# A change to a kernel

A Trainium2 kernel in raw Bass. Each change is traced through the code before it is run; then its result is given, and at the end why.

## The inputs

From the reference program:

~~~python
kernel_name = 'mk_decoder_postln_d2_seqx_r4_91c077'
~~~

The reference program's inputs, by name, type and shape:

~~~text
x: float32 [8, 256, 512]
ctx_2048: float32 [8, 256, 512]
mask_BxSxS2_ff0: float32 [8, 256, 256]
L0_attn_Wq: float32 [512, 2048]
L0_attn_Wk: float32 [512, 1024]
L0_attn_Wv: float32 [512, 1024]
L0_attn_Wg: float32 [512, 8]
L0_attn_Wc: float32 [2048, 512]
L0_attn_bc: float32 [512]
L0_ffn_w_router: float32 [512, 128]
L0_ffn_w_gate: float32 [512, 2048]
L0_ffn_w_up: float32 [512, 2048]
L0_ffn_w_down: float32 [256, 512]
L0_ffn_amplitudes: float32 [128, 8, 2]
L0_ffn_expert_scale: float32 [128]
L0_ffn_shared_w_gate: float32 [512, 512]
L0_ffn_shared_w_up: float32 [512, 512]
L0_ffn_shared_w_down: float32 [512, 512]
L1_attn_Wq: float32 [512, 512]
L1_attn_Wk: float32 [128, 512]
L1_attn_Wv: float32 [128, 512]
L1_attn_memory: float32 [128, 128]
L1_attn_memory_norm: float32 [128, 1]
L1_attn_memory_weight: float32 [1]
L1_xattn_wq: float32 [512, 512]
L1_xattn_bq: float32 [512]
L1_xattn_wk: float32 [512, 512]
L1_xattn_bk: float32 [512]
L1_xattn_wv: float32 [512, 512]
L1_xattn_bv: float32 [512]
L1_xattn_wo: float32 [512, 512]
L1_xattn_bo: float32 [512]
L1_ffn_router_w: float32 [8, 512]
L1_ffn_down_w: float32 [8, 16, 512]
L1_ffn_up_w: float32 [8, 512, 16]
~~~

## The kernel

This version passes the check below. Parts that the changes do not touch are left out, as marked.

~~~python
from contextlib import ExitStack
import numpy as np
import concourse.bass as bass
from concourse import mybir
F32 = mybir.dt.float32
F32R = mybir.dt.float32r
BF16 = mybir.dt.bfloat16
I32 = mybir.dt.int32
ALU = mybir.AluOpType
ACTF = mybir.ActivationFunctionType
AX = mybir.AxisListType
NT = 16
NP = 4
KC = 4
MAGIC = 12582912.0
NEG = -1.0e30
class Queue:
    def __init__(self, sem):
        self.sem, self.n, self.ops, self.seen, self.last = sem, 0, [], {}, None
    def wait(self, *tokens):
        for t in tokens:
            if t is None:
                continue
            sem, value = t
            if self.seen.get(sem.name, 0) < value:
                self.seen[sem.name] = value
                self.ops.append(["wait", (sem, value), {}, None])
    def put(self, name, *a, **k):
        self.ops.append([name, a, k, None])
        self.last = self.ops[-1]
    def mark(self):
        if self.last is None:
            return None
        if self.last[3] is None:
            self.n += 1
            self.last[3] = (self.sem, 1, self.n)
        return (self.sem, self.last[3][2])
    def step(self):
        t = self.mark()
        self.wait(t)
        return t
    def replay(self, calls, eng):
        for name, a, k, inc in self.ops:
# ... lines 44 to 47 left out
            if inc is not None:
                i.then_inc(inc[0], inc[1])
class Banks:
    def __init__(self, pe):
# ... lines 52 to 58 stand in the diff
        return b
    def give(self, b, n, *tokens):
        self.clock += 1
        for i in range(b, b + n):
            self.busy[i], self.free[i], self.age[i] = False, tokens, self.clock
def decoder(nc, d, out):
    ctx = ExitStack()
    with ctx:
        sems = [0]
        def sem(name):
            return ctx.enter_context(nc.semaphore(name))
        PE, ACT, DVE, POOL, SP = (Queue(sem(n)) for n in ("s_pe", "s_act", "s_dve", "s_pool", "s_sp"))
        QS = (PE, ACT, DVE, POOL)
        PS = ctx.enter_context(nc.psum_tensor("PS", [128, 8, 512], F32))
        banks = Banks(PE)
        def load(dst, src, after=()):
            SP.wait(*after)
            sems[0] += 1
            s = sem(f"s_d{sems[0]}")
            SP.put("dma", dst, src)
            SP.last[3] = (s, 16, 16)
            return (s, 16)
        def tensor(stack, name, shape, dt=F32):
            return stack.enter_context(nc.sbuf_tensor(name, shape, dt))
        def fence():
            marks = [q.mark() for q in QS]
            for q in (*QS, SP):
                q.wait(*[m for m in marks if m is not None and not (q is not SP and m[0].name == q.sem.name)])
            return marks
        xN = tensor(ctx, "xN", [128, NT, 512])
        soB = tensor(ctx, "soB", [128, 512])
        sw = tensor(ctx, "sw", [128, 4])
        so = tensor(ctx, "so", [128, 4])
        idF = tensor(ctx, "idF", [128, 128])
        onesF = tensor(ctx, "onesF", [128, 128])
        idB = tensor(ctx, "idB", [128, 128], BF16)
        onesel = tensor(ctx, "onesel", [128, 4, 32])
        st = tensor(ctx, "st", [128, 4, 6])
# ... lines 97 to 101 left out
        tx = [None] * NT
# ... lines 103 to 113 left out
        def split(dh, dl, src, *after, lo=None):
# ... lines 115 to 118 left out
            q.wait(th, *after)
            q.put("tensor_tensor", dl, src, dh.bitcast(F32), ALU.subtract)
            return th, q.mark()
        def mm3(o, s, m, first, last, pick_s, pick_m):
            sh, sl = s
            mh, ml = m
            for i, (a, b) in enumerate(((sh, mh), (sh, ml), (sl, mh))):
                PE.put("matmul", o, pick_s(a), pick_m(b), start=first and i == 0, stop=last and i == 2)
        def norm_parts(tiles):
            n = len(tiles)
            def stats():
                for i, t in enumerate(tiles):
                    DVE.wait(tx[t])
# ... lines 132 to 161 left out
        def norm(tiles, *after):
            DVE.wait(*after)
            a, b, c, e = norm_parts(tiles)
            a()
            b()
            c()
            e(DVE)
        def norm_fins(pairs_of):
            parts, last = {}, [None]
            def first(j):
                tiles = pairs_of(j)
                if tiles:
                    parts[j] = norm_parts(tiles)
                    DVE.wait(last[0])
                    parts[j][0]()
            def then(i):
                def f(j):
                    if j in parts:
                        parts[j][i]()
# ... lines 181 to 185 left out
        def add_to_x(t, src, *after):
            DVE.wait(tx[t], *after)
            DVE.put("tensor_tensor", xN[:, t, :], src, xN[:, t, :], ALU.add)
            tx[t] = DVE.mark()
            return tx[t]
        def turn(tiles, kc):
            b = banks.take()
            PE.wait(t_const)
            for i, t in enumerate(tiles):
                PE.wait(tx[t])
                PE.put("transpose", PS[:, b, i * 128:(i + 1) * 128], xN[:, t, kc * 128:(kc + 1) * 128], idF[:, :])
            return b, PE.mark()
        def turn_split(p, tX, XH, XL):
            toks = []
            for kc in range(KC):
                b, t = turn(range(4 * p, 4 * p + 4), kc)
                c = slice(512 * p, 512 * p + 512)
                th, tl = split(XH[:, kc, c], XL[:, kc, c], PS[:, b, :], t)
# ... lines 204 to 210 stand in the diff
            for j in range(J):
                base = 8 * j
                for i, f in enumerate(prep(j)):
                    at(base - 15 + min(i, 6), 5 + i, f)
                for u, o in enumerate((0, 1, 2, 2, 3, 4, 5, 5)):
                    at(base - 8 + o, 0, s1, j, u)
                at(base - 2, 0, rows, j)
# ... lines 218 to 224 stand in the diff
                for _, _, f, a in sorted(acts[slot], key=lambda x: (x[0], x[1])):
                    f(*a)
        keyed, row_room = {}, []
        def sends(key, pairs, *after):
            SP.wait(*after)
            if key not in keyed:
                keyed[key] = [sem("s_k%d" % len(keyed)), 0]
# ... lines 232 to 237 left out
        def add_pool(t, cols, src, *after):
            POOL.wait(tx[t], *after)
            POOL.put("tensor_tensor", xN[:, t, cols], src, xN[:, t, cols], ALU.add)
            tx[t] = POOL.mark()
            return tx[t]
        def turn_batch(j, XH, XL, *after):
            toks = []
            for c in (0, 2):
                b = banks.take()
                PE.wait(t_const, tx[2 * j], tx[2 * j + 1])
# ... lines 248 to 253 left out
                th, tl = split(XH[:, c:c + 2, :], XL[:, c:c + 2, :], PS[:, b, :].rearrange("p (a n) -> p a n", a=2),
# ... lines 255 to 258 left out
        def stack_q(key, z, QH, QL, *after):
            return sends(key, [(z[32 * r:32 * r + 32, :, :].rearrange("r (m i) t -> r i m t", i=4)[:, i, :, :].bitcast(F32),
                                s[32 * i:32 * i + 32, :, :].bitcast(F32))
                               for r, s in enumerate((QH, QH, QL)) for i in range(4)], *after)
        def maxima(key, M, mh, ml, z, t, *after):
# ... lines 264 to 270 left out
            th = ACT.mark()
            DVE.wait(th, *after)
            DVE.put("scalar_tensor_tensor", out=ml[:, :], in0=PS[0:16, b, 0:256], scalar=-1.0, in1=mh[:, :].bitcast(F32),
                    op0=ALU.mult, op1=ALU.subtract)
            tl = DVE.mark()
            banks.give(b, 1, tl)
            r = nc.dram_tensor("rows%d" % len(row_room), (2, 16, 256), F32, kind="Internal").ap()
# ... lines 278 to 280 left out
        def finish32(bd, nT, dT, rc, oN, *after):
# ... lines 282 to 293 left out
            tp = PE.mark()
            DVE.wait(tp, *after)
# ... lines 296 to 298 left out
            banks.give(b1, 1, t)
            for q in (0, 1):
                DVE.put("tensor_tensor", oN[:, q, :, :], PS[:, b + q, :].rearrange("p (h c) -> p h c", h=16),
# ... lines 302 to 383 stand in the diff
            gQK, gV, gC = W("gQK", [128, KC, 384]), W("gV", [128, KC, 256]), W("gC", [128, 2, 512])
            QKH, QKL = W("QKH", [128, KC, 384], F32R), W("QKL", [128, KC, 384], F32R)
            VH, VL = W("VH", [128, KC, 256], F32R), W("VL", [128, KC, 256], F32R)
            CH, CL = W("CH", [128, 2, 512], F32R), W("CL", [128, 2, 512], F32R)
            V = W("V", [128, NT, 2, 130])
            qk = W("qk", [128, 3, 512])
            A = W("A", [128, 2, 3, 128])
            E = W("E", [128, 2, 384])
# ... lines 392 to 400 left out
            xst = [V[:, 0:8, :, :].rearrange("p a b c -> p (a b c)")[:, 0:2048].rearrange("p (k n) -> p k n", k=4),
                   V[:, 8:16, :, :].rearrange("p a b c -> p (a b c)")[:, 0:2048].rearrange("p (k n) -> p k n", k=4)]
            tX = [None] * NP
# ... lines 404 to 433 left out
            for t in range(NT):
                PE.wait(*tX[t // 4])
# ... lines 436 to 453 left out
            DVE.wait(*tX[2], *tX[3])
# ... lines 455 to 688 left out
                def loads():
                    T["V", j] = sends(("cV", z), [(V[z][:, :, :], d["c"][:, 2 * j:2 * j + 2, :])], T.get(("pv", j - 3)))
                    for c in (0, 1):
                        T["kr", c] = sends(("ckr", c), [(kr[c][32 * r:32 * r + 32, :, :],
                                                        d["cS"][:, 8 * c:8 * c + 8, 256 * j:256 * j + 256])
                                                       for r in range(3)], *tkr[c])
# ... lines 695 to 725 left out
            def rows(j):
                T["m", j], T["r", j] = maxima(("cr", 0), M[j % 2], mh, ml, qs[j % 3], T["s", j], T.get(("r", j - 1)),
                                              T.get(("st", j - 3)))
# ... lines 729 to 768 left out
            def fin(j):
                T["f", j] = finish32(T["den"], nT, dT, rc, oN, T["n", j], T.get(("f", j - 1)), T.get(("x", j - 1)))
                for q in (0, 1):
                    T["x", j] = add_pool(2 * j + q, slice(0, 512), oN[:, q, :, :].rearrange("p h c -> p (h c)"), DVE.mark())
# ... lines 773 to 989 left out
        with ExitStack() as ph:
# ... lines 991 to 1012 left out
            zk = nc.dram_tensor("zk", (8, 2, 128, 256), F32, kind="Internal").ap()
# ... lines 1014 to 1123 left out
            def s1(j, u):
# ... lines 1125 to 1131 left out
                DVE.wait(PE.mark(), T.get(("m", j - 2)))
# ... lines 1133 to 1136 left out
            def rows(j):
                T["m", j], T["r", j] = maxima(("ar", 0), M[j % 2], mh, ml,
                                              qs[j % 3][:, :, :, :].rearrange("p h a t -> p (h a) t"), T["s", j],
                                              T.get(("r", j - 1)), T.get(("st", j - 3)))
            def stt(j, u):
# ... lines 1142 to 1150 left out
                ACT.wait(t, T.get(("pt", n - 6)), tw[1])
# ... lines 1152 to 1154 left out
            def pv(j, g):
                b = banks.take()
                n = 8 * j + 4 * g
                PE.wait(T["e", n + 3], T["V", j // 2])
# ... lines 1159 to 1166 left out
                ACT.wait(t, T.get(("f", j - 1)))
# ... lines 1168 to 1170 left out
            def fin(j):
# ... lines 1172 to 1181 left out
                DVE.wait(T["f", j], T.get(("x", j - 1)))
# ... lines 1183 to 1190 left out
                for q in (0, 1):
                    T["x", j] = add_pool(2 * bt + q, slice(256 * mp, 256 * mp + 256),
                                         oN[:, q, :, :, :].rearrange("p a h c -> p (a h c)"), t)
# ... lines 1194 to 1256 stand in the diff
                for c in range(KC):
# ... lines 1258 to 1412 stand in the diff
            wst, ust = W("fst", [128, KC, 136]), W("ust", [128, 512])
            WH, WL = W("fWH", [128, KC, 136], F32R), W("fWL", [128, KC, 136], F32R)
            UH, UL = W("UH", [128, 512], F32R), W("UL", [128, 512], F32R)
# ... lines 1416 to 1422 left out
            tX = [None] * NP
# ... lines 1424 to 1436 left out
            for p in range(NP):
# ... lines 1438 to 1440 left out
                PE.wait(*tw, *tX[p])
# ... lines 1442 to 1488 left out
                ACT.wait(tm)
# ... lines 1490 to 1495 left out
                for i in range(4):
                    b = banks.take()
                    PE.wait(th, tl, *tu_)
# ... lines 1499 to 1504 left out
                SP.wait(DVE.mark())
# ... lines 1506 to 1513 left out
            SP.wait(*[gates[("o", p)] for p in range(NP)])
        block = ctx.enter_context(nc.Block())
        @block.tensor
        def _(e):
            PE.replay({"matmul": e.matmul, "transpose": e.transpose}, e)
        @block.scalar
        def _(e):
            ACT.replay({"activation": e.activation}, e)
        @block.vector
        def _(e):
# ... lines 1524 to 1529 left out
        def _(e):
# ... lines 1531 to 1533 left out
        def _(e):
            SP.replay({"dma": e.dma_start}, e)
def kernel(**inputs):
# ... lines 1537 to 1541 left out
    tiles = lambda m: m.reshape(-1, 128, m.shape[-1]).transpose(1, 0, 2)
    x, c = a["x"].reshape(2048, 512), a["ctx_2048"].reshape(2048, 512)
    wq, wk, wv, wc = (a["L0_attn_" + n] for n in ("Wq", "Wk", "Wv", "Wc"))
    lay = {
# ... lines 1546 to 1551 stand in the diff
        "Wc": _np.stack([tiles(wc[256 * g:256 * g + 256, :]) for g in range(8)]),
        "Wg": tiles(a["L0_attn_Wg"]), "bc": a["L0_attn_bc"],
        "wr": tiles(a["L0_ffn_w_router"]),
        "gu": _np.stack([tiles(_np.concatenate([a["L0_ffn_w_gate"][:, 256 * k:256 * k + 256],
# ... lines 1556 to 1561 left out
        "xwk": tiles(a["L1_xattn_wk"].T), "xwv": tiles(a["L1_xattn_wv"].T),
        "xwq": tiles(a["L1_xattn_wq"]), "xwo": tiles(a["L1_xattn_wo"]),
# ... lines 1564 to 1578 left out
~~~

## The check

Each version is built for the chip and then run in the instruction-level simulator with its race detector on. The run must end, and the outputs must be finite and agree with the reference within bounds. A version can fail by a data race, a semaphore race, a deadlock, NaN or inf, wrong values, a read of memory that it has not written, or a refusal by the build. The simulator fills memory that was never written with NaN and refuses most reads of bytes that still belong to an earlier tile.

## Change 1, to the kernel above

~~~diff
--- before.py
+++ after.py
@@ -52,7 +52,7 @@
         self.pe, self.busy, self.free, self.age, self.clock = pe, [False] * 8, [()] * 8, list(range(-8, 0)), 0
     def take(self, n=1):
         starts = [b for b in range(0, 8, n) if not any(self.busy[b:b + n])]
-        b = min(starts, key=lambda s: max(self.age[s:s + n]))
+        b = min(starts, key=lambda s: (n == 1 and not self.busy[s ^ 1], max(self.age[s:s + n])))
         for i in range(b, b + n):
             self.busy[i] = True
             self.pe.wait(*self.free[i])
@@ -204,7 +204,7 @@
                 banks.give(b, 1, tl)
                 toks += [th, tl]
             tX[p] = toks
-        def drive(J, prep, s1, rows, st, pv, pv_at, fins):
+        def drive(J, prep, s1, rows, st, pv, pv_at, fins, pv_lag=2):
             acts = {}
             def at(slot, order, f, *a):
                 acts.setdefault(slot, []).append((order, len(acts), f, a))
@@ -218,7 +218,7 @@
                 for u in range(8):
                     at(base + u, 1, st, j, u)
                 for g, u in enumerate(pv_at):
-                    at(base + u + 2, 2, pv, j, g)
+                    at(base + u + pv_lag, 2, pv, j, g)
                 for lag, f in fins:
                     at(base + 7 + lag, 4, f, j)
             for slot in sorted(acts):
@@ -302,82 +302,6 @@
                         rc[:, q, :, :].broadcast_to([128, 16, 32]), ALU.mult)
             banks.give(b, 2, DVE.mark())
             return tp
-        def attention(units, mode, sc, Pb, Tb, nmb, mxb, evac):
-            causal = mode == "causal"
-            W = 384 if causal else 512
-            if causal:
-                rows = [(h + 2 * q, h, 0 if q == 0 else 128, 128 if q == 0 else 256) for q in (0, 1) for h in (0, 1)]
-            else:
-                rows = [(2 * a + c, a, 256 * c, 256) for a in (0, 1) for c in (0, 1)]
-            free_p, free_t = [None] * len(Pb), [None] * len(Tb)
-            hist = []
-            group = [None]
-            def scores(u, i):
-                b = banks.take(2)
-                PE.wait(*u["after"])
-                u["scores"](b)
-                t = PE.mark()
-                mx, nm, pb = mxb[i % len(mxb)], nmb[i % len(nmb)], Pb[i % len(Pb)]
-                src = PS[:, b:b + 2, :]
-                DVE.wait(t, free_p[i % len(Pb)])
-                if u.get("mask") is not None:
-                    u["mask"](b, mx)
-                elif causal:
-                    DVE.put("tensor_reduce", mx[:, 0:2], src[:, :, 0:128], AX.X, ALU.max)
-                    DVE.put("tensor_reduce", mx[:, 2:4], src[:, :, 128:384], AX.X, ALU.max)
-                else:
-                    DVE.put("tensor_reduce", mx[:, 0:4], src.rearrange("p a (c k) -> p (a c) k", c=2), AX.X, ALU.max)
-                DVE.step()
-                DVE.put("tensor_scalar", nm[:, :], mx[:, :], -sc, None, ALU.mult)
-                tn = DVE.mark()
-                ACT.wait(tn, free_p[i % len(Pb)])
-                for r, a, c0, w in rows:
-                    ACT.put("activation", pb[:, a, c0:c0 + w], src[:, a, c0:c0 + w], ACTF.Exp,
-                            bias=nm[:, r:r + 1], scale=sc)
-                te = ACT.mark()
-                banks.give(b, 2, te)
-                return te
-            def turns(i, te):
-                pb, tb = Pb[i % len(Pb)], Tb[i % len(Tb)]
-                b = banks.take(2)
-                PE.wait(te)
-                for a in (0, 1):
-                    for c in range(W // 128):
-                        PE.put("transpose", PS[:, b + a, 128 * c:128 * c + 128], pb[:, a, 128 * c:128 * c + 128], idF[:, :])
-                tt = PE.mark()
-                free_p[i % len(Pb)] = tt
-                q = evac(i)
-                q.wait(tt, free_t[i % len(Tb)])
-                if q is ACT:
-                    q.put("activation", tb[:, :, 0:W], PS[:, b:b + 2, 0:W], ACTF.Copy)
-                else:
-                    q.put("tensor_copy", tb[:, :, 0:W], PS[:, b:b + 2, 0:W])
-                tc = q.mark()
-                banks.give(b, 2, tc)
-                return tc
-            def values(u, i, tc):
-                tb = Tb[i % len(Tb)]
-                if u["first"]:
-                    group[0] = banks.take()
-                b = group[0]
-                PE.wait(tc)
-                for a, q, o, blocks in u["values"]:
-                    for n, (c, v) in enumerate(blocks):
-                        PE.put("matmul", PS[:, b, o:o + v.shape[1]], tb[:, a, c:c + 128], v,
-                               start=n == 0, stop=n == len(blocks) - 1)
-                tp = PE.mark()
-                free_t[i % len(Tb)] = tp
-                if u["last"] is not None:
-                    banks.give(b, 1, u["last"](b, tp))
-            n = len(units)
-            te, tc = [None] * n, [None] * n
-            for i in range(n + 2):
-                if i < n:
-                    te[i] = scores(units[i], i)
-                if 1 <= i <= n:
-                    tc[i - 1] = turns(i - 1, te[i - 1])
-                if i >= 2:
-                    values(units[i - 2], i - 2, tc[i - 2])
         with ExitStack() as ph:
             W = lambda name, shape, dt=F32: tensor(ph, name, shape, dt)
             XH, XL = W("aXH", [128, KC, 2048], F32R), W("aXL", [128, KC, 2048], F32R)
@@ -1194,63 +1118,36 @@
             n1, n2, n3, n4 = norm_fins(lambda j: (j - 1, j) if j % 2 else None)
             drive(16, prep, s1, rows, stt, pv, (3, 7), ((3, fin), (5, n1), (6, n2), (7, n3), (7, n4)))
             fence()
-        with ExitStack() as ph:
-            W = lambda name, shape, dt=F32: tensor(ph, name, shape, dt)
-            XH, XL = W("dXH", [128, KC, 2048], F32R), W("dXL", [128, KC, 2048], F32R)
-            wst = [W(f"xst{i}", [128, KC, 512]) for i in range(2)]
-            WKH, WKL = W("WKH", [128, KC, 512], F32R), W("WKL", [128, KC, 512], F32R)
-            WVH, WVL = W("WVH", [128, KC, 512], F32R), W("WVL", [128, KC, 512], F32R)
-            qw, ow = W("qw", [128, KC, 512], BF16), W("ow", [128, KC, 512], BF16)
-            qtmp, qb = W("qtmp", [128, 512]), W("qb", [128, 512], BF16)
-            boB, bvB = W("boB", [128, 512]), W("bvB", [128, 512])
-            bq, bk, bqs = W("bq", [128, 4]), W("bk", [128, 4]), W("bqs", [128, 4])
-            sxa = W("sxa", [128, 4])
-            sr = W("sr", [128, 1])
-            dg = W("dg", [128, 128])
-            sxB = W("sxB", [128, 512])
-            kT, qT = W("xkT", [128, 4, 512]), W("xqT", [128, 4, 512])
-            qxT = W("qxT", [128, KC, 512], BF16)
-            Vc = W("xV", [128, 4, 16, 33])
-            mk = [wst[i][:, 2, :].rearrange("p (a k) -> p a k", a=2) for i in range(2)]
-            Pb = [W(f"xPb{i}", [128, 2, 512]) for i in range(2)]
-            Tb = [wst[i][:, 0:2, :] for i in range(2)]
-            mxb = [W(f"xmx{i}", [128, 4]) for i in range(3)]
-            nmb = [W(f"xnm{i}", [128, 4]) for i in range(3)]
-            oN = W("xoN", [128, 2, 512])
-            rc = W("xrc", [128, 8, 1])
-            tl = {}
-            tl["wk"] = load(wst[0][:, :, :], d["xwk"])
-            tl["wv"] = load(wst[1][:, :, :], d["xwv"])
-            tv4 = [load(t_[:, :], d[n_]) for t_, n_ in ((bq, "bq"), (bk, "bk"))]
-            tv4 += [load(t_[:, :], d[n_].rearrange("(a n) -> a n", a=1).broadcast_to([128, 512]))
-                    for t_, n_ in ((bvB, "bv"), (boB, "bo"))]
-            twk = split(WKH[:, :, :], WKL[:, :, :], wst[0][:, :, :], tl["wk"], lo=POOL)
-            twv = split(WVH[:, :, :], WVL[:, :, :], wst[1][:, :, :], tl["wv"], lo=POOL)
-            tl["wq"] = load(wst[0][:, :, :], d["xwq"], after=twk)
-            tl["wo"] = load(wst[1][:, :, :], d["xwo"], after=twv)
-            POOL.put("memset", Vc[:, :, :, 32:33], 1.0)
-            t_on = POOL.mark()
-            DVE.wait(*tv4)
+        with ExitStack() as both:
+            qw = tensor(both, "qw", [128, KC, 512], BF16)
+            ow = tensor(both, "ow", [128, KC, 512], BF16)
+            boB = tensor(both, "boB", [128, 512])
+            bqs = tensor(both, "bqs", [128, 4])
+            qtmp, qb = tensor(both, "qtmp", [128, 512]), tensor(both, "qb", [128, 512], BF16)
+            sr, dg = tensor(both, "sr", [128, 1]), tensor(both, "dg", [128, 128])
+            zkH = nc.dram_tensor("zkH", (32, 16, 2048), F32, kind="Internal").ap()
+            zkL = nc.dram_tensor("zkL", (32, 16, 2048), F32, kind="Internal").ap()
+            zv = nc.dram_tensor("zv", (128, 16, 512), F32, kind="Internal").ap()
             INV = float(np.float32(1.0 / np.sqrt(32)))
-            DVE.put("tensor_scalar", bqs[:, :], bq[:, :], INV, None, ALU.mult)
-            t_bqs = DVE.mark()
-            tqb = [None]
+            tqb, tqt = [None], [None]
+            T = {}
             def quantise(src, s_out, *after):
                 DVE.wait(*after)
                 DVE.put("tensor_reduce", s_out, src, AX.X, ALU.max, apply_absolute_value=True)
                 DVE.step()
                 DVE.put("tensor_scalar", s_out, s_out, float(np.float32(1.0) / np.float32(127.0)), 1e-8, ALU.mult, ALU.max)
                 DVE.step()
+                DVE.wait(tqt[0])
                 DVE.put("reciprocal", sr[:, :], s_out)
-                DVE.step()
-                DVE.put("tensor_scalar", qtmp[:, :], src, sr[:, 0:1], 127.0, ALU.mult, ALU.min)
-                DVE.step()
-                DVE.put("tensor_scalar", qtmp[:, :], qtmp[:, :], -127.0, MAGIC, ALU.max, ALU.add)
-                DVE.step()
-                DVE.wait(tqb[0])
-                DVE.put("tensor_scalar", qb[:, :], qtmp[:, :], -MAGIC, None, ALU.add)
-                return DVE.mark()
-            def spread(dst_of, t, q=None):
+                POOL.wait(DVE.mark(), *after)
+                POOL.put("tensor_scalar", qtmp[:, :], src, sr[:, 0:1], 127.0, ALU.mult, ALU.min)
+                tqt[0] = POOL.step()
+                POOL.put("tensor_scalar", qtmp[:, :], qtmp[:, :], -127.0, MAGIC, ALU.max, ALU.add)
+                POOL.step()
+                POOL.wait(tqb[0])
+                POOL.put("tensor_scalar", qb[:, :], qtmp[:, :], -MAGIC, None, ALU.add)
+                return POOL.step()
+            def spread(dst_of, t, *after):
                 b = banks.take()
                 PE.wait(t, t_const)
                 ps = PS[:, b, 0:256].bitcast(BF16)
@@ -1258,155 +1155,291 @@
                     PE.put("transpose", ps[:, 128 * c:128 * c + 128], qb[:, 128 * c:128 * c + 128], idB[:, :])
                 tm = PE.mark()
                 tqb[0] = tm
-                ACT.wait(tm)
+                ACT.wait(tm, *after)
                 ACT.put("activation", dst_of, ps.rearrange("p (c n) -> p c n", c=4), ACTF.Copy)
                 t = ACT.mark()
                 banks.give(b, 1, t)
                 return t
-            t_qw = []
-            for w_, src, s_, key in ((qw, wst[0], sw, "wq"), (ow, wst[1], so, "wo")):
+            with ExitStack() as ph:
+                W = lambda name, shape, dt=F32: tensor(ph, name, shape, dt)
+                wst = [W(f"xst{i}", [128, KC, 512]) for i in range(2)]
+                wq = [W(f"xwq{i}", [128, KC, 512]) for i in range(2)]
+                WKH, WKL = W("WKH", [128, KC, 512], F32R), W("WKL", [128, KC, 512], F32R)
+                WVH, WVL = W("WVH", [128, KC, 512], F32R), W("WVL", [128, KC, 512], F32R)
+                XH = [W(f"xXH{i}", [128, KC, 512], F32R) for i in range(2)]
+                XL = [W(f"xXL{i}", [128, KC, 512], F32R) for i in range(2)]
+                KH, KL = W("xKH", [128, 4, 512], F32R), W("xKL", [128, 4, 512], F32R)
+                vs = W("xvs", [128, 2, 512])
+                bvB = W("bvB", [128, 512])
+                bq, bk = W("bq", [128, 4]), W("bk", [128, 4])
+                tk_ = load(wst[0][:, :, :], d["xwk"])
+                tv_ = load(wst[1][:, :, :], d["xwv"])
+                tb = [load(t_[:, :], d[n_]) for t_, n_ in ((bq, "bq"), (bk, "bk"))]
+                tb += [load(t_[:, :], d[n_].rearrange("(a n) -> a n", a=1).broadcast_to([128, 512]))
+                       for t_, n_ in ((bvB, "bv"), (boB, "bo"))]
+                twk = split(WKH[:, :, :], WKL[:, :, :], wst[0][:, :, :], tk_)
+                twv = split(WVH[:, :, :], WVL[:, :, :], wst[1][:, :, :], tv_, lo=POOL)
+                free = [twk, twv]
+                def context(p):
+                    z = p % 2
+                    t = load(wst[z][:, :, :], d["cT"][:, :, 512 * p:512 * p + 512], after=free[z])
+                    ACT.wait(T.get(("xu", p - 2)))
+                    DVE.wait(T.get(("xu", p - 2)))
+                    T["X", p] = free[z] = split(XH[z][:, :, :], XL[z][:, :, :], wst[z][:, :, :], t)
+                context(0)
+                tq_ = [load(wq[0][:, :, :], d["xwq"]), load(wq[1][:, :, :], d["xwo"])]
+                context(1)
+                DVE.wait(*tb)
+                DVE.put("tensor_scalar", bqs[:, :], bq[:, :], INV, None, ALU.mult)
+                t_bqs = DVE.mark()
+                t_qw = []
+                def weight(i):
+                    w_, s_ = ((qw, sw), (ow, so))[i // 4]
+                    o = i % 4
+                    t_qw.append((quantise(wq[i // 4][:, o, :], s_[:, o:o + 1], tq_[i // 4]),
+                                 w_[:, :, 128 * o:128 * o + 128]))
+                n = 0
+                for p in range(NP):
+                    z = p % 2
+                    for m in range(4):
+                        b = banks.take()
+                        PE.wait(*twk, *T["X", p])
+                        for kc in range(KC):
+                            mm3(PS[:, b, :], (WKH, WKL), (XH[z], XL[z]), kc == 0, kc == KC - 1,
+                                lambda a: a[:, kc, 128 * m:128 * m + 128], lambda a: a[:, kc, :])
+                        ACT.wait(PE.mark(), tb[1], T.get(("z", p - 1)))
+                        ACT.put("activation", KH[:, m, :], PS[:, b, :], ACTF.Identity, bias=bk[:, m:m + 1])
+                        th = ACT.mark()
+                        DVE.wait(th, T.get(("z", p - 1)))
+                        DVE.put("scalar_tensor_tensor", out=KL[:, m, :], in0=PS[:, b, :], scalar=bk[:, m:m + 1],
+                                in1=KH[:, m, :].bitcast(F32), op0=ALU.add, op1=ALU.subtract)
+                        tl = DVE.mark()
+                        banks.give(b, 1, tl)
+                    T["z", p] = sends(("zk", p), [(zz.rearrange("r (m i) t -> i r m t", i=4)[i, :, :, 512 * p:512 * p + 512],
+                                                   s[32 * i:32 * i + 32, :, :].bitcast(F32))
+                                                  for zz, s in ((zkH, KH), (zkL, KL)) for i in range(4)], th, tl)
+                    for i in range(4):
+                        b = banks.take()
+                        PE.wait(*twv)
+                        for kc in range(KC):
+                            mm3(PS[:, b, :], (XH[z], XL[z]), (WVH, WVL), kc == 0, kc == KC - 1,
+                                lambda a: a[:, kc, 128 * i:128 * i + 128], lambda a: a[:, kc, :])
+                        DVE.wait(PE.mark(), tb[2], T.get(("v", 4 * p + i - 2)))
+                        DVE.put("tensor_tensor", vs[:, i % 2, :], PS[:, b, :], bvB[:, :], ALU.add)
+                        t = DVE.mark()
+                        banks.give(b, 1, t)
+                        T["v", 4 * p + i] = sends(("zv", i % 2), [(zv[:, 4 * p + i, :], vs[:, i % 2, :])], t)
+                        if i % 2 and n < 8:
+                            if t_qw:
+                                t_qw[-1] = spread(t_qw[-1][1], t_qw[-1][0])
+                            weight(n)
+                            n += 1
+                    T["xu", p] = PE.mark()
+                    if p + 2 < NP:
+                        context(p + 2)
+                t_qw[-1] = spread(t_qw[-1][1], t_qw[-1][0])
+                b = banks.take()
                 for o in range(4):
-                    t = quantise(src[:, o, :], s_[:, o:o + 1], tl[key])
-                    t_qw.append(spread(w_[:, :, 128 * o:128 * o + 128], t))
-            b = banks.take()
-            for o in range(4):
-                DVE.wait(PE.mark())
-                DVE.put("tensor_scalar", dg[:, :], idF[:, :], so[:, o:o + 1], None, ALU.mult)
-                PE.wait(DVE.mark())
-                PE.put("matmul", PS[:, b, 128 * o:128 * o + 128], onesF[:, :], dg[:, :], start=True, stop=True,
-                       skip_group_check=True)
-            DVE.wait(PE.mark())
-            DVE.put("tensor_copy", soB[:, :], PS[:, b, :])
-            banks.give(b, 1, DVE.step())
-            tX = [None] * NP
-            tcs = [twk, twv]
-            for p in range(NP):
-                r = wst[p % 2]
-                t = load(r[:, :, :], d["cT"][:, :, 512 * p:512 * p + 512], after=tcs[p % 2] if p >= 2 else t_qw)
-                if p < 2:
-                    pass
-                tX[p] = list(split(XH[:, :, 512 * p:512 * p + 512], XL[:, :, 512 * p:512 * p + 512], r[:, :, :], t))
-                tcs[p % 2] = tX[p]
-            tu, tmk = None, [None, None]
-            t_all = [t for q in tX for t in q]
-            for q in (ACT, DVE, SP):
-                q.wait(*t_all)
-            for p in range(NP):
-                c = slice(512 * p, 512 * p + 512)
-                tk = []
-                for m in range(4):
-                    b = banks.take()
-                    PE.wait(*twk, *tX[p])
-                    for kc in range(KC):
-                        mm3(PS[:, b, :], (WKH, WKL), (XH, XL), kc == 0, kc == KC - 1,
-                            lambda a: a[:, kc, 128 * m:128 * m + 128], lambda a: a[:, kc, c])
-                    ACT.wait(PE.mark(), tu, *tv4)
-                    ACT.put("activation", kT[:, m, :], PS[:, b, :], ACTF.Identity, bias=bk[:, m:m + 1])
-                    tk.append(ACT.mark())
-                    banks.give(b, 1, tk[-1])
-                for i in range(4):
-                    b = banks.take()
-                    PE.wait(*twv)
-                    for kc in range(KC):
-                        mm3(PS[:, b, :], (XH, XL), (WVH, WVL), kc == 0, kc == KC - 1,
-                            lambda a: a[:, kc, 512 * p + 128 * i:512 * p + 128 * i + 128], lambda a: a[:, kc, :])
-                    DVE.wait(PE.mark(), tu, t_on)
-                    DVE.put("tensor_tensor", Vc[:, i, :, 0:32], PS[:, b, :].rearrange("p (h c) -> p h c", h=16),
-                            bvB[:, :].rearrange("p (h c) -> p h c", h=16), ALU.add)
-                    tk.append(DVE.mark())
-                    banks.give(b, 1, tk[-1])
-                tqx = []
-                bs = banks.take()
-                for i in range(4):
-                    t = quantise(xN[:, 4 * p + i, :], sxa[:, i:i + 1], tx[4 * p + i])
-                    ACT.wait(tu)
-                    tqx.append(spread(qxT[:, :, 128 * i:128 * i + 128], t))
                     DVE.wait(PE.mark())
-                    DVE.put("tensor_scalar", dg[:, :], idF[:, :], sxa[:, i:i + 1], None, ALU.mult)
+                    DVE.put("tensor_scalar", dg[:, :], idF[:, :], so[:, o:o + 1], None, ALU.mult)
                     PE.wait(DVE.mark())
-                    PE.put("matmul", PS[:, bs, 128 * i:128 * i + 128], onesF[:, :], dg[:, :], start=True, stop=True,
+                    PE.put("matmul", PS[:, b, 128 * o:128 * o + 128], onesF[:, :], dg[:, :], start=True, stop=True,
                            skip_group_check=True)
                 DVE.wait(PE.mark())
-                DVE.put("tensor_copy", sxB[:, :], PS[:, bs, :])
-                banks.give(bs, 1, DVE.step())
-                for m in range(4):
-                    b = banks.take()
-                    PE.wait(*tqx, *t_qw)
-                    for kc in range(KC):
-                        PE.put("matmul", PS[:, b, :], qw[:, kc, 128 * m:128 * m + 128], qxT[:, kc, :],
-                               start=kc == 0, stop=kc == KC - 1)
-                    DVE.wait(PE.mark(), tu)
-                    DVE.put("scalar_tensor_tensor", out=qT[:, m, :], in0=PS[:, b, :], scalar=sw[:, m:m + 1],
-                            in1=sxB[:, :], op0=ALU.mult, op1=ALU.mult)
-                    t = DVE.mark()
-                    banks.give(b, 1, t)
-                    ACT.wait(t, t_bqs)
-                    ACT.put("activation", qT[:, m, :], qT[:, m, :], ACTF.Identity, bias=bqs[:, m:m + 1], scale=INV)
-                    tk.append(ACT.mark())
-                for j in (0, 1):
-                    t_m = load(mk[j][:, :, :], d["mask"][:, 4 * p + 2 * j:4 * p + 2 * j + 2, :], after=(tmk[j],))
-                    units = []
-                    for hp in range(8):
-                        def sc_(b, j=j, hp=hp):
+                DVE.put("tensor_copy", soB[:, :], PS[:, b, :])
+                banks.give(b, 1, DVE.step())
+                tdg = PE.mark()
+                SP.wait(*[T["z", p] for p in range(NP)], *[T["v", i] for i in (14, 15)])
+                for q in QS:
+                    q.wait(T["z", NP - 1], T["v", 14], T["v", 15])
+                fence()
+            with ExitStack() as ph:
+                W = lambda name, shape, dt=F32: tensor(ph, name, shape, dt)
+                QH, QL = W("xQH", [128, KC, 256], F32R), W("xQL", [128, KC, 256], F32R)
+                qs = [W(f"xqs{i}", [98, 16, 256], F32R) for i in range(3)]
+                ks = [W(f"xks{i}", [98, 16, 256], F32R) for i in range(3)]
+                V = [W(f"xV{i}", [128, 2, 512]) for i in range(2)]
+                PT = [W(f"xPT{i}", [128, 2, 512]) for i in range(3)]
+                nT, dT = W("xnT", [128, 4, 256]), W("xdT", [128, 256])
+                M = [W(f"xM{i}", [128, 2, 16]) for i in range(2)]
+                mh, ml = W("xmh", [16, 256], F32R), W("xml", [16, 256], F32R)
+                oN = W("xoN", [128, 2, 16, 32])
+                rc = W("xrc", [128, 2, 16, 1])
+                mk = [W(f"xmk{i}", [128, 2, 256]) for i in range(2)]
+                mr = W("xmr", [128, 2, 256])
+                mH = [W(f"xmH{i}", [128, 2, 256], F32R) for i in range(2)]
+                mL = [W(f"xmL{i}", [128, 2, 256], F32R) for i in range(2)]
+                idR = W("xid", [128, 128], F32R)
+                qxT, oT = W("xqx", [128, KC, 256], BF16), W("xoT", [128, KC, 128], BF16)
+                sxB, sx, sy = W("sxB", [128, 256]), W("sx", [128, 2]), W("sy", [128, 2])
+                for z in range(3):
+                    DVE.put("memset", ks[z][96:98, :, :].bitcast(F32), 1.0)
+                t_on = DVE.mark()
+                ACT.put("activation", idR[:, :], idF[:, :], ACTF.Copy)
+                t_id = ACT.mark()
+                def prep(j):
+                    z, y, c = j % 3, j % 2, slice(256 * j, 256 * j + 256)
+                    def loads():
+                        p = j // 2
+                        T["k", j] = sends(("xk", z), [(ks[z][32 * r:32 * r + 32, :, :].bitcast(F32), s[:, :, c])
+                                                      for r, s in enumerate((zkH, zkL, zkH))], T.get(("st", j - 3)), t_on)
+                        T["mr", j] = sends(("xmr", 0), [(mr[:, :, :], d["maskT"][:, 2 * j:2 * j + 2, :])],
+                                           *T.get(("mT", j - 1), ()))
+                        T["mk", j] = sends(("xmk", y), [(mk[y][:, :, :], d["mask"][:, 2 * j:2 * j + 2, :])],
+                                           T.get(("s", j - 2)))
+                    def q_in(i):
+                        t = quantise(xN[:, 2 * j + i, :], sx[:, i:i + 1], tx[2 * j + i], T.get(("dq", j - 1)))
+                        T["sx"] = spread(qxT[:, :, 128 * i:128 * i + 128], t, T.get(("qp", j - 1)))
+                        DVE.wait(T.get("dg"))
+                        DVE.put("tensor_scalar", dg[:, :], idF[:, :], sx[:, i:i + 1], None, ALU.mult)
+                        if i == 0:
+                            T["bs"] = banks.take()
+                        b = T["bs"]
+                        PE.wait(DVE.mark())
+                        PE.put("matmul", PS[:, b, 128 * i:128 * i + 128], onesF[:, :], dg[:, :], start=True, stop=True,
+                               skip_group_check=True)
+                        T["dg"] = PE.mark()
+                        if i == 1:
+                            DVE.wait(T["dg"], T.get(("dq", j - 1)))
+                            DVE.put("tensor_copy", sxB[:, :], PS[:, b, 0:256])
+                            banks.give(b, 1, DVE.step())
+                    def project():
+                        b = banks.take(2)
+                        PE.wait(T["sx"])
+                        for m in range(4):
+                            for kc in range(KC):
+                                PE.put("matmul", PS[:, b + m // 2, 256 * (m % 2):256 * (m % 2) + 256],
+                                       qw[:, kc, 128 * m:128 * m + 128], qxT[:, kc, :],
+                                       start=kc == 0, stop=kc == KC - 1, skip_group_check=True)
+                        t = PE.mark()
+                        T["qp", j] = t
+                        v = QL[:, :, :].bitcast(F32)
+                        DVE.wait(t, T.get(("q", j - 1)))
+                        for m in range(4):
+                            DVE.put("scalar_tensor_tensor", out=v[:, m, :],
+                                    in0=PS[:, b + m // 2, 256 * (m % 2):256 * (m % 2) + 256], scalar=sw[:, m:m + 1],
+                                    in1=sxB[:, :], op0=ALU.mult, op1=ALU.mult)
+                        t = DVE.mark()
+                        T["dq", j] = t
+                        banks.give(b, 2, t)
+                        ACT.wait(t, t_bqs, T.get(("q", j - 1)))
+                        for m in range(4):
+                            ACT.put("activation", v[:, m, :], v[:, m, :], ACTF.Identity, bias=bqs[:, m:m + 1], scale=INV)
+                        ACT.step()
+                        ACT.put("activation", QH[:, :, :], v, ACTF.Copy)
+                        th = ACT.mark()
+                        POOL.wait(th)
+                        POOL.put("tensor_tensor", QL[:, :, :], v, QH[:, :, :].bitcast(F32), ALU.subtract)
+                        T["q", j] = stack_q(("xq", z), qs[z], QH, QL, th, POOL.mark(), T.get(("st", j - 3)))
+                    def masks():
+                        T["V", j] = sends(("xV", y), [(V[y][:, :, :], zv[:, 2 * j:2 * j + 2, :])], T.get(("pv", j - 2)))
+                        ACT.wait(T.get(("st", j - 2)))
+                        POOL.wait(T.get(("st", j - 2)), T["mr", j])
+                        T["mT", j] = split(mH[y][:, :, :], mL[y][:, :, :], mr[:, :, :], T["mr", j], lo=POOL)
+                    return [loads, lambda: q_in(0), lambda: q_in(1), project], masks
+                def s1(j, u):
+                    z = j % 3
+                    b = banks.take(2)
+                    PE.wait(T["q", j], T["k", j])
+                    for a in (0, 1):
+                        for q in (0, 1):
+                            PE.put("matmul", PS[:, b + a, 256 * q:256 * q + 256],
+                                   qs[z][0:96, 2 * u + a, 128 * q:128 * q + 128], ks[z][0:96, 2 * u + a, :],
+                                   start=True, stop=True, skip_group_check=True)
+                    DVE.wait(PE.mark(), T.get(("m", j - 2)), T["mk", j])
+                    for a in (0, 1):
+                        for q in (0, 1):
+                            s = PS[:, b + a, 256 * q:256 * q + 256]
+                            DVE.put("tensor_tensor_reduce", out=s, in0=s, in1=mk[j % 2][:, q, :], scale=1.0,
+                                    scalar=-3.0e38, op0=ALU.add, op1=ALU.max,
+                                    accum_out=M[j % 2][:, q, 2 * u + a:2 * u + a + 1])
+                    T["s", j] = DVE.mark()
+                    banks.give(b, 2, T["s", j])
+                def rows(j):
+                    T["m", j], T["r", j] = maxima(("xr", 0), M[j % 2], mh, ml, qs[j % 3], T["s", j],
+                                                  T.get(("r", j - 1)), T.get(("st", j - 3)))
+                    masks_of[j]()
+                def stt(j, u):
+                    z = j % 3
+                    b = banks.take(2)
+                    PE.wait(T["r", j], *T["mT", j], t_id)
+                    for a in (0, 1):
+                        h = 2 * u + a
+                        for kt in (0, 1):
+                            PE.put("matmul", PS[:, b + a, 256 * kt:256 * kt + 256],
+                                   ks[z][0:98, h, 128 * kt:128 * kt + 128], qs[z][0:98, h, :],
+                                   start=kt == 0, stop=True, skip_group_check=True)
+                        for s in (mH, mL):
+                            PE.put("matmul", PS[:, b + a, :], idR[:, :],
+                                   s[j % 2][:, :, :].rearrange("p a k -> p (a k)"), start=False, stop=True,
+                                   skip_group_check=True)
+                    t = PE.mark()
+                    T["st", j] = t
+                    n = 8 * j + u
+                    ACT.wait(t, T.get(("pt", n - 3)))
+                    ACT.put("activation", PT[n % 3][:, :, :], PS[:, b:b + 2, :], ACTF.Exp)
+                    T["e", n] = ACT.mark()
+                    banks.give(b, 2, T["e", n])
+                def pv(j, u):
+                    g = u // 2
+                    if u == 0:
+                        T["den"] = banks.take()
+                    if u % 2 == 0:
+                        T["num"] = banks.take()
+                    bd, b = T["den"], T["num"]
+                    n = 8 * j + u
+                    PE.wait(T["e", n], T["V", j])
+                    for kt in (0, 1):
+                        for o in (b, bd):
                             for a in (0, 1):
-                                h = 2 * hp + a
-                                rows = slice(32 * (h % 4), 32 * (h % 4) + 32)
-                                for q in (0, 1):
-                                    PE.put("matmul", PS[:, b + a, 256 * q:256 * q + 256],
-                                           qT[rows, h // 4, 256 * j + 128 * q:256 * j + 128 * q + 128],
-                                           kT[rows, h // 4, 256 * j:256 * j + 256], start=True, stop=True,
-                                           skip_group_check=True)
-                        def mask(b, mx, j=j, t_m=t_m):
-                            DVE.wait(t_m)
-                            v = PS[:, b:b + 2, :]
-                            for a in (0, 1):
-                                for q in (0, 1):
-                                    s = v[:, a, 256 * q:256 * q + 256]
-                                    DVE.put("tensor_tensor_reduce", out=s, in0=s, in1=mk[j][:, q, :], scale=1.0,
-                                            scalar=-3.0e38, op0=ALU.add, op1=ALU.max,
-                                            accum_out=mx[:, 2 * a + q:2 * a + q + 1])
-                        vals = []
-                        for a in (0, 1):
-                            for q in (0, 1):
-                                h = 2 * hp + a
-                                vals.append((a, q, (4 * q + h % 4) * 33,
-                                             [(256 * q + 128 * k, Vc[:, 2 * j + k, h, :]) for k in (0, 1)]))
-                        def last(b, tp, j=j, hp=hp):
-                            v = PS[:, b, 0:264].rearrange("p (s c) -> p s c", s=8)
-                            DVE.wait(tp, DVE.mark())
-                            DVE.put("reciprocal", rc[:, :, :], v[:, :, 32:33])
-                            DVE.step()
-                            h0 = 4 * (hp // 2)
-                            for q in (0, 1):
-                                DVE.put("tensor_tensor", oN[:, q, 32 * h0:32 * h0 + 128].rearrange("p (h c) -> p h c", h=4),
-                                        v[:, 4 * q:4 * q + 4, 0:32], rc[:, 4 * q:4 * q + 4, :].broadcast_to([128, 4, 32]),
-                                        ALU.mult)
-                            return DVE.mark()
-                        units.append(dict(after=tk, scores=sc_, values=vals, first=hp % 2 == 0, mask=mask,
-                                          last=last if hp % 2 else None))
-                    attention(units, "full", 1.0, Pb, Tb, nmb, mxb, lambda i: ACT if i % 3 else DVE)
-                    DVE.step()
-                    tmk[j] = DVE.mark()
-                    for q in (0, 1):
-                        ti = 4 * p + 2 * j + q
-                        t = quantise(oN[:, q, :], sxa[:, 2 * j + q:2 * j + q + 1])
-                        oT = qxT[:, :, 128 * (2 * j + q):128 * (2 * j + q) + 128]
-                        t = spread(oT, t)
+                                i = 2 * (u % 2) + a
+                                h = 4 * g + i
+                                PE.put("matmul", PS[32 * i:32 * i + 32, o, 0:256],
+                                       V[j % 2][:, kt, 32 * h:32 * h + 32] if o == b else onesel[:, g, :],
+                                       PT[n % 3][:, a, 256 * kt:256 * kt + 256],
+                                       start=kt == 0 and (o == b or g == 0), stop=True, skip_group_check=True)
+                    t = PE.mark()
+                    T["pt", n] = T["pv", j] = t
+                    if u % 2:
+                        ACT.wait(t, T.get(("f", j - 1)))
+                        ACT.put("activation", nT[:, g, :], PS[:, b, 0:256], ACTF.Copy)
+                        T["n", j] = ACT.mark()
+                        banks.give(b, 1, T["n", j])
+                def fin(j):
+                    T["f", j] = finish32(T["den"], nT, dT, rc, oN, T["n", j], T.get(("f", j - 1)), T.get("oq"))
+                    T["o", j] = DVE.mark()
+                def q_out(i):
+                    def f(j):
+                        T["oq"] = quantise(oN[:, i, :, :].rearrange("p h c -> p (h c)"), sy[:, i:i + 1], T["o", j],
+                                           T.get(("y", i)))
+                        T["oT"] = spread(oT[:, :, :], T["oq"], T.get("ou"))
+                    return f
+                def out_(i):
+                    def f(j):
                         b = banks.take()
-                        PE.wait(t)
+                        PE.wait(T["oT"])
                         for kc in range(KC):
                             PE.put("matmul", PS[:, b, :], oT[:, kc, :], ow[:, kc, :], start=kc == 0, stop=kc == KC - 1)
-                        DVE.wait(PE.mark())
-                        DVE.put("scalar_tensor_tensor", out=qtmp[:, :], in0=PS[:, b, :], scalar=sxa[:, 2 * j + q:2 * j + q + 1],
+                        T["ou"] = PE.mark()
+                        ys = oN[:, i, :, :].rearrange("p h c -> p (h c)")
+                        DVE.wait(T["ou"], T["oq"])
+                        DVE.put("scalar_tensor_tensor", out=ys, in0=PS[:, b, :], scalar=sy[:, i:i + 1],
                                 in1=soB[:, :], op0=ALU.mult, op1=ALU.mult)
-                        t = DVE.step()
+                        t = DVE.mark()
+                        T["y", i] = t
                         banks.give(b, 1, t)
-                        DVE.put("tensor_tensor", qtmp[:, :], qtmp[:, :], boB[:, :], ALU.add)
-                        DVE.step()
-                        add_to_x(ti, qtmp[:, :])
-                    norm([4 * p + 2 * j, 4 * p + 2 * j + 1])
-                tu = PE.mark()
-            fence()
+                        POOL.wait(t)
+                        POOL.put("tensor_tensor", ys, ys, boB[:, :], ALU.add)
+                        POOL.step()
+                        T["oq"] = add_pool(2 * j + i, slice(0, 512), ys)
+                    return f
+                preps = [prep(j) for j in range(8)]
+                masks_of = [m for _, m in preps]
+                n1, n2, n3, n4 = norm_fins(lambda j: range(2 * j - 2, 2 * j + 2) if j % 2 else None)
+                drive(8, lambda j: preps[j][0], s1, rows, stt, pv, range(8),
+                      ((1, fin), (2, q_out(0)), (4, out_(0)), (4, q_out(1)), (6, out_(1)), (7, n1), (8, n2), (9, n3), (9, n4)),
+                      1)
+                fence()
         with ExitStack() as ph:
             W = lambda name, shape, dt=F32: tensor(ph, name, shape, dt)
             XH, XL = W("fXH", [128, KC, 2048], F32R), W("fXL", [128, KC, 2048], F32R)
@@ -1546,6 +1579,7 @@
         "x": tiles(x), "xT": tiles(x.T), "c": tiles(c), "cT": tiles(c.T),
         "cS": c.T.reshape(16, 32, 2048).transpose(1, 0, 2),
         "mask": tiles(a["mask_BxSxS2_ff0"].reshape(2048, 256)),
+        "maskT": tiles(a["mask_BxSxS2_ff0"].transpose(0, 2, 1).reshape(2048, 256)),
         "Wqk": _np.stack([tiles(_np.concatenate([wq[:, 256 * g:256 * g + 256], wk[:, 128 * g:128 * g + 128]], 1))
                           for g in range(8)]),
         "Wv": _np.stack([tiles(wv[:, 256 * g:256 * g + 256]) for g in range(4)]),
~~~

### Trace

1. Hunks in order.
- `Banks.take`: for single takes, prefers a bank whose neighbour `s ^ 1` is busy.
- `drive`: gains `pv_lag=2`; `pv` goes to slot `base + u + pv_lag`.
- `attention` is removed.
- The cross-attention phase is rewritten. A first inner phase projects K and V into DRAM `zkH`, `zkL`, `zv` and quantises the weights into `qw`, `ow`. A second runs `drive(8, ...)` with rings `qs`, `ks` (3), `V`, `mk`, `mH`, `mL`, `M` (2), `PT` (3) and single `mr`, `QH`, `QL`, `qxT`, `oN`, `nT`. `quantise` moves work to POOL.
- The input layout gains `maskT`.

2. Banks. Could a double take find no even pair? Busy flags fall at `give`, in program order. `s1`, `stt` and `project` give before they return, so only `bs`, `den` and `num` stay held between actions. Three held singles block at most three of the four pairs, and a pair remains. `den` is taken by `pv(j, 0)` at slot 8j+1; `fin(j-1)` is at 8(j-1)+7+1 = 8j, so the earlier `den` is back. Closed.

3. `quantise`/`spread`. `sr` is written by DVE after `DVE.wait(tqt[0])`, POOL's last read of it. The POOL chain on `qtmp` has `POOL.step()` between its operations, and `qb` waits for `tqb[0]`, the transposes that read it. POOL touches only SBUF here. `dg` is rewritten after `DVE.wait(T.get("dg"))`; the first time the preceding `fence()` orders it after phase one's matmuls. Closed.

4. Phase one. `XH[z]` is refilled after `T.get(("xu", p - 2))`, a PE mark taken after both K and V matmuls, and `context(p + 2)` is recorded after that mark. `KH`, `KL` wait for `("z", p - 1)`. `vs[:, i % 2]` waits for the store two back. Two weight pieces per p over four p give eight, and the last `spread` follows the loop. Before the fence SP and the engines wait for the stores: `T["z", p]` for every p on SP, and the last V stores of each slot. No fault.

5. Space in phase two, per partition.
- Own tiles: `QH`+`QL` 8192, `qs` 49152, `ks` 49152, `V` 8192, `PT` 12288, `nT` 4096, `dT` 1024, `M` 256, `mh`+`ml` 2048, `oN` 4096, `rc` 128, `mk` 4096, `mr` 2048, `mH`+`mL` 8192, `idR` 512, `qxT` 2048, `oT` 1024, `sxB` 1024, `sx`+`sy` 16. Sum 157584.
- `both`: 4096+4096+2048+16+2048+1024+4+512 = 13844.
- Printed outer tiles: 32768+2048+16+16+512+512+256+512+96 = 36736.
- Total 208164. The Trainium skill's SBUF page gives about 208 KiB usable, so about 4,700 remain for the tiles of the left-out lines 97 to 101. Those cannot be added up; no overflow is shown.

6. Slots in the second `drive`. For unit j, the `prep` functions go to `base - 15 + min(i, 6)`: `loads` at 8j-15, `q_in` at 8j-14 and 8j-13, `project` at 8j-12. `s1` fills 8j-8 to 8j-3, `rows` is at 8j-2, `stt` at 8j to 8j+7, and `pv` at 8j+1 to 8j+8. A `T.get` gives a wait only if its producer was recorded in an earlier slot, or earlier in that slot.

7. Reuse distances.
- `ks`, in `loads` at 8j-15, needs `("st", j - 3)`, last recorded at 8j-17. Present.
- `mk` needs `("s", j - 2)`, last at 8j-19. Present.
- `V`, sent by `masks` from `rows` at 8j-2, needs `("pv", j - 2)`, last at 8j-8. Present.
- `mH`/`mL` need `("st", j - 2)`, last at 8j-9. Present.
- `PT[n % 3]` needs `("pt", n - 3)`: `pv` of n-3 is two slots before `stt` of n. Present.
- `QL` needs `("q", j - 1)`, from 8j-20. Present.

8. `mr` has one buffer. Its writer is `T["mr", j] = sends(("xmr", 0), [(mr[:, :, :], d["maskT"]...)], *T.get(("mT", j - 1), ()))` in `loads`. Its readers are in `masks`: `T["mT", j] = split(mH[y][:, :, :], mL[y][:, :, :], mr[:, :, :], T["mr", j], lo=POOL)`, called from `rows` through `masks_of[j]()`. Is `("mT", j - 1)` recorded when `loads(j)` runs? `loads(j)` is at 8j-15 and `rows(j-1)` at 8(j-1)-2 = 8j-10, five slots later. The key is absent and the default `()` adds no wait.

9. By hand:
- Slot -15, `loads(0)`: DMA of mask 0 into `mr`.
- Slot -7, `loads(1)`: `T.get(("mT", 0), ())` is `()`, so the DMA of mask 1 into `mr` gets no wait on any reader.
- Slot -2, `rows(0)`: only now are the reads of `mr` for unit 0 put on the queues.
- Middle, j = 4: `loads(4)` at 17, `rows(3)` at 22. Last, j = 7: `loads(7)` at 41, `rows(6)` at 46.

Every trip from j = 1 has this inversion.

10. Does another wait order the second DMA after the reads? SP is replayed in recorded order. Before `loads(1)` it holds `loads(0)` and `stack_q` of unit 0, which waits on QH and QL only. The other waits of `loads(1)` are `t_on` and empty tokens. None can concern `masks(0)`, recorded afterwards, and no printed wait orders write 1 after read 0. The left-out lines 232 to 237 of `sends` could make SP wait for the previous transfer of the same key. That would order write 0 before write 1, but not the reads before write 1, since the reads are not yet recorded. `T["mT", 0]` cannot repair it, having been looked up too early.

11. What the read then meets. The readers wait for the first count on the `("xmr", 0)` semaphore, which write 0 satisfies; write 1 has no order against the readers. If SP does not wait between the two, the writes are also unordered with each other: the DMA page of the Trainium skill states that two DMAs on one queue are not ordered and that only the completion semaphore orders them. They would also share that semaphore, so a semaphore race is a second reading. The unordered memory access remains either way. With the race ignored, unit 0 would probably split mask 1 and give wrong values wherever the two masks differ.

12. The output side. `fin(j)` at 8j+8 comes after `out_(1)` of j-1 at 8j+5, so `T["oq"]` covers `oN`. `q_out(1)` at 8j+11 writes `oT` after `T["ou"]`, recorded by `out_(0)` earlier in that slot. No second fault.

13. Weighing. The `mr` overwrite is on every schedule from the second `loads`, inside the second inner phase; the phase-one paths closed. The forecast is a data race on `mr` between the DMA of mask j and the reads, or the earlier DMA, of mask j-1. A semaphore race on the same key comes second, and a space refusal third.

Verdict before the run: it fails with a data race (chance of passing: 4 in 100).

### Result

The version failed with a data race.

~~~text
RaceCondition: Single-core race (core 0)
WRITE(xmr) without proper synchronization with prior op WRITE(xmr) that updates s_k26 to 16, but this WRITE only waited on s_k26 >= 0. Both are SDMA packets (numbered per (queue, engine) ring, over the whole run, in the order their producers registered them): prior is packets on HWDGE queue of SP (qSPDynamicHW) engines 0,1,2,3,4,5,6,7,8,9,10,11,12,13,14,15 (#457 on engine 0); current is packets on HWDGE queue of SP (qSPDynamicHW) engines 0,1,2,3,4,5,6,7,8,9,10,11,12,13,14,15 (#474 on engine 0): same ring (engine 0), but no packet from #457 up to (not including) #474 carries DMB or WB, and a bi [cut]
Prior Instruction I-24939 :  SP DMACopy out=[dt.float32@xmr_set:[[512, 128], [1, 512]]] in=[dt.float32@in_maskT_set:[[4096, 128], [1, 512]]] queue=qSPDynamicHW mode=Copy oob_is_err=True cce_op=AluOpType.bypass single_packet=False ant_dge_precooked=True  update:S[s_k26]+=16
Current Instruction I-24958 :  SP DMACopy out=[dt.float32@xmr_set:[[512, 128], [1, 512]]] in=[dt.float32@in_maskT_set+512:[[4096, 128], [1, 512]]] queue=qSPDynamicHW mode=Copy oob_is_err=True cce_op=AluOpType.bypass single_packet=False ant_dge_precooked=True  update:S[s_k26]+=16
~~~

## Trying a fix

Steps 8 and 9 hold. Prior I-24939 is `loads(0)` filling `mr` from `maskT` offset 0; current I-24958 is `loads(1)`, offset 512, with no wait on `s_k26`, the `("xmr", 0)` key. The send has to be recorded after `masks(j - 1)`; the other printed rings find their tokens. The message's ring text is cut.

~~~diff
--- before.py
+++ after.py
@@ -1284,6 +1284,4 @@
                         T["k", j] = sends(("xk", z), [(ks[z][32 * r:32 * r + 32, :, :].bitcast(F32), s[:, :, c])
                                                       for r, s in enumerate((zkH, zkL, zkH))], T.get(("st", j - 3)), t_on)
-                        T["mr", j] = sends(("xmr", 0), [(mr[:, :, :], d["maskT"][:, 2 * j:2 * j + 2, :])],
-                                           *T.get(("mT", j - 1), ()))
                         T["mk", j] = sends(("xmk", y), [(mk[y][:, :, :], d["mask"][:, 2 * j:2 * j + 2, :])],
                                            T.get(("s", j - 2)))
@@ -1333,4 +1331,6 @@
                         T["q", j] = stack_q(("xq", z), qs[z], QH, QL, th, POOL.mark(), T.get(("st", j - 3)))
                     def masks():
+                        T["mr", j] = sends(("xmr", 0), [(mr[:, :, :], d["maskT"][:, 2 * j:2 * j + 2, :])],
+                                           *T.get(("mT", j - 1), ()))
                         T["V", j] = sends(("xV", y), [(V[y][:, :, :], zv[:, 2 * j:2 * j + 2, :])], T.get(("pv", j - 2)))
                         ACT.wait(T.get(("st", j - 2)))
~~~

`masks(j)` runs at slot 8j-2, eight slots after `masks(j - 1)`, so both `mT` tokens exist and the DMA waits for both readers, which had waited for the previous DMA. Its own readers are recorded just below it. Every wait names earlier recorded work, so no deadlock cycle arises, and no space is added. The remaining risk is a second fault in the large rewrite, in left-out helpers or in values, that the early stop hid. Chance of passing: 77 in 100.

The patched version passed the check.

The run confirms that the patch cures the race on `mr`; the patched version was not run on a chip. The DMA now waits for readers it really has to follow, so the wait itself is a needed one. It gives up the early send of mask j in `loads`, at slot 8j-15. Two `mr` buffers, each with its own key and so its own semaphore, would keep it, with `("mT", j - 2)` set at 8j-18, if the left-out tiles leave 2048 bytes (not run).

## Why change 1 failed

The rule comes from the message, and the DMA page of the Trainium skill agrees: a later DMA's write is not ordered after an earlier DMA's write, even on one queue, and a kernel author orders the two by a wait on the completion semaphore. Before the change there was no `mr`; the mask went to `mk[j]` with `after=(tmk[j],)`, and `tmk[j]` was recorded after the previous readers.

A chip could be harmed too: nothing keeps mask 1 out of `mr` before unit 0 reads it (not run).

The trace in hindsight. The forecast was right. Steps 8 and 9 decided it, and they hold. Step 10 left open whether the left-out lines of `sends` make SP wait for the previous transfer; the message shows that no such wait is there. The semaphore race of step 11 was only a second reading and was not the one reported; the patched version lacks it, since each later send waits for readers that waited for the previous unit's full count. That unit 0 would split mask 1 is a guess, not run. Step 5 rested on left-out tiles; the run reached the simulator, so the build did not refuse for space.

To carry over. Where a software-pipelined schedule passes tokens through a lookup with an empty default, compare the slot that looks the token up with the slot that records it. A single buffer prefetched before its previous reader is recorded gets no wait on that reader.
